# A change to a kernel

A Trainium2 kernel in raw Bass. Each change is traced through the code before it is run; then its result is given, and at the end why.

## The inputs

From the reference program:

~~~python
kernel_name = 'mk_audio_tower_d1_tok_aud1d512_r4_2ed2b3'
~~~

The reference program's inputs, by name, type and shape:

~~~text
x: float32 [64, 5000]
L0_tok_weight: float32 [16, 5000, 128]
L0_tok_bias: float32 [16, 128]
L0_tok_mask: float32 [5000, 128]
L0_attn_W_dq: float32 [128, 64]
L0_attn_W_uq: float32 [64, 128]
L0_attn_W_qr: float32 [64, 16]
L0_attn_W_dkv: float32 [128, 85]
L0_attn_W_ukv: float32 [85, 256]
L0_attn_W_kr: float32 [128, 16]
L0_attn_W_o: float32 [128, 128]
L0_attn_q_ln_g: float32 [64]
L0_attn_q_ln_b: float32 [64]
L0_attn_kv_ln_g: float32 [85]
L0_attn_kv_ln_b: float32 [85]
L0_ffn_gate_w: float32 [64, 128]
L0_ffn_w1: float32 [64, 128, 64]
L0_ffn_w3: float32 [64, 128, 64]
L0_ffn_w2: float32 [64, 64, 128]
L0_ffn_sw1: float32 [128, 128]
L0_ffn_sw3: float32 [128, 128]
L0_ffn_sw2: float32 [128, 128]
~~~

## The kernel

This version passes the check below. Parts that the changes do not touch are left out, as marked.

~~~python
import math
from contextlib import ExitStack
from itertools import islice
import numpy as np
import concourse.bass as bass
from concourse import mybir
ALU = mybir.AluOpType
ACT = mybir.ActivationFunctionType
AX = mybir.AxisListType
F32 = mybir.dt.float32
BF16 = mybir.dt.bfloat16
U32 = mybir.dt.uint32
I32 = mybir.dt.int32
P = 128
B, S, G, D = 64, 16, 5000, 128
NCH = 2 * B * (S // 2) // P
GC = G // P
GREM = G - GC * P
UC = GC // 3
UNITS = 6
RING = 2 * UNITS
NH, DH, R = 8, 16, 2
DK = DH + R
QP, KVP, RD = D // 2, 2 * D // 3, D // 8
E, H = 64, 64
SLOTS, SLOTS2 = 64, 32
NCH1 = 5
DIRECT = NCH - 2
ROWS = (E * SLOTS, E * SLOTS2)
PAIRS = E // 2
PG = 4
GROUPS1, GROUPS = ROWS[0] // (PG * P), sum(ROWS) // (PG * P)
ROUTE_SCALE = 2.5
CAP = 256
GATHERED_EARLY = 4
WREM = 16
LEAD = 3
SCATTERED = {4: (0,), 5: (1,), 6: (2, 3), 7: (4,)}
HELD = 4
POOL_SHARE = (3, 3)
VECTOR_SHARE = (2, 1, 1, 1, 1)
EPS = 1e-5
NEG = -3.0e38
SCALE = 1.0 / math.sqrt(DK)
FAR = 100000.0
C_ID, C_IOTA, C_COS, C_SIN, C_PAR, C_W = 0, 128, 192, 208, 224, 226
C_QKV = 2 * P
M_BEFORE, M_UPTO, M_SAME, M_W = 0, P, 2 * P, 3 * P
def EXPERTS(g):
    slots = SLOTS if g < GROUPS1 else SLOTS2
    count = PG * P // slots
    return (g if g < GROUPS1 else g - GROUPS1) * count, count, slots
def X_BANK(i):
    return (0, 3, 4, 6, 0)[i]
def T_BANK(g):
    return 2 if g < GROUPS1 else (0, 2)[g % 2]
def U_BANK(g):
    return 5 if g == 1 else 1 if g < GROUPS1 else (1, 5)[g % 2]
def M_BANK(g):
    return 4 if g < GROUPS1 else (3, 4)[g % 2]
def Y_BANK(g):
    return 7 if g < GROUPS1 else (7, 6)[g % 2]
def A_BANK(j):
    return {NCH - 2: 0, NCH - 1: 5}.get(j, 6)
def MASK_BANK(t):
    return (5, 7, 2)[t]
def SPLIT(t):
    return HELD + (2, 2, 4)[t]
def QUARTER(t, n):
    edges = (0, HELD, SPLIT(t), 10, UC)
    return edges[n], edges[n + 1]
def MID_TILE(g):
    return g % 2 + (0 if g < GROUPS1 else 2)
def shape_constants():
    c = np.zeros((P, C_W), np.float32)
    c[:, C_ID:C_ID + P] = np.eye(P)
    c[:, C_IOTA:C_IOTA + E] = np.arange(E)
    c[:, C_COS:C_COS + S] = np.cos(np.arange(S))
    c[:, C_SIN:C_SIN + S] = np.sin(np.arange(S))
    c[:, C_PAR:C_PAR + 2] = np.arange(P)[:, None] // SLOTS == np.arange(2)[None]
    return c
def order_masks():
    half, batch = np.arange(P) // B, np.arange(P) % B
    m = np.zeros((P, M_W), np.float32)
    m[:, M_BEFORE:M_BEFORE + P] = batch[:, None] < batch[None, :]
    m[:, M_UPTO:M_UPTO + P] = batch[:, None] <= batch[None, :]
    m[:, M_SAME:M_SAME + P] = batch[:, None] * 2 + half[:, None] < batch[None, :] * 2 + half[None, :]
    return m
def tower_kernel(nc, x, tok_w, tok_b, tok_mask, W_dq, W_uq, W_qr, W_dkv, W_ukv, W_kr, W_o,
                 q_ln_g, q_ln_b, kv_ln_g, kv_ln_b, gate_w, w1, w3, w2, sw1, sw3, sw2, consts, masks, out):
    with ExitStack() as ctx:
        def sb(name, shape, dt=F32):
            return ctx.enter_context(nc.sbuf_tensor(name, shape, dt))
        def sem(name):
            return ctx.enter_context(nc.semaphore(name))
        xs_dram, ys_dram = ([nc.dram_tensor(f"expert_{name}_{r + 1}", (ROWS[r], D), F32, kind="Internal").ap()
                             for r in range(2)] for name in ("inputs", "outputs"))
        bank = [ctx.enter_context(nc.psum_tensor(f"bank{i}", [P, 512], F32)) for i in range(8)]
# ... lines 99 to 105 left out
        ltri = sb("ltri", [P, P], BF16)
        ones = sb("ones", [P, P], BF16)
        wproj = sb("wproj", [P, QP + KVP])
        wuq = sb("wuq", [P, D])
        wukv = sb("wukv", [P, 2 * D])
        lnp = sb("lnp", [P, 4])
        woT = sb("woT", [P, D])
        gwT = sb("gwT", [P, E])
        rope_in = sb("rope_in", [P, 2, RD])
        wkr = sb("wkr", [P, S, R, NH])
        wqr = sb("wqr", [P, S, R, NH])
        half = sb("half", [P, 2])
        shift = sb("shift", [P, 2])
        offset = sb("offset", [P, 2])
        hres = sb("hres", [P, NCH, D])
        xf = sb("xf", [P, NCH, D])
        xfT = sb("xfT", [P, NCH * P])
        xnT = sb("xnT", [P, P])
        oT = sb("oT", [P, P])
        stats = sb("stats", [P, 4, 6])
        warm = sb("warm", [P, 1])
        mv = sb("mv", [P, 4, 2])
        rstd = sb("rstd", [P, 4])
        qkn = sb("qkn", [P, QP + KVP])
        cqT = sb("cqT", [P, P])
        ckvT = sb("ckvT", [P, P])
# ... lines 132 to 139 left out
        topi = sb("topi", [P, NCH, 8], U32)
# ... lines 141 to 145 left out
        rank = sb("rank", [P, 2])
        slot = sb("slot", [P, NCH, 2])
# ... lines 148 to 150 left out
        def ring_view(a, n):
            return ring[:, a:a + n]
# ... lines 153 to 177 left out
        def far(j):
            return bank[A_BANK(j)][:, 2 * P:2 * P + 2]
        def raw(j):
            return bank[A_BANK(j)][:, 0:(2 * j + 2) * NH]
        def o_raw(j):
            return bank[A_BANK(j)][:, P:P + D]
        more = [bank[1][:, 0:2 * D], bank[1][:, 2 * D:4 * D], bank[4][:]]
        query = bank[3][:, C_QKV:C_QKV + D].rearrange("p (h d) -> p h d", d=DH)
        query_rope = bank[3][:, C_QKV + D:C_QKV + D + RD].rearrange("p (r h) -> p h r", r=R)
        ident = cst[:, C_ID:C_ID + P]
        iota = cst[:, C_IOTA:C_IOTA + E]
        s_x, s_cst, s_rem, s_mrem = sem("x_in"), sem("cst_in"), sem("rem_in"), sem("mrem_in")
        s_pw, s_qw, s_tw, s_sw = sem("proj_w_in"), sem("qkv_w_in"), sem("turned_w_in"), sem("shared_w_in")
        s_mask = [sem(f"mask_in{t}") for t in range(3)]
        s_ring = [sem(f"ring_in{i}") for i in range(RING)]
        s_w13, s_w2 = sem("w13_in"), sem("w2_in")
        s_xs = [sem(f"xs_in{i}") for i in range(GROUPS // 2)]
        s_ones, s_onesx, s_ltri, s_zsrc, s_zero = (sem("ones_set"), sem("ones_row_set"), sem("ltri_set"),
                                                   sem("zero_source"), [sem("slots_zeroed_1"), sem("slots_zeroed_2")])
        s_xTp, s_xTs, s_wTp, s_wT, s_rope = (sem("x_transposed"), sem("xT_copied"), sem("w_transposed"),
                                             sem("wT_copied"), sem("rope_turned"))
        s_masked, s_pmask, s_remm, s_tok = sem("piece_masked"), sem("unit_masked_pool"), sem("rem_masked"), sem("third_summed")
        s_held = sem("mask_held")
        s_hres = sem("h_kept")
        s_var_h, s_var_qk, s_var_h2 = sem("variance_h"), sem("variance_qk"), sem("variance_h2")
        s_rstd_h, s_rstd_qk, s_rstd_h2 = sem("rstd_h"), sem("rstd_qk"), sem("rstd_h2")
        s_off = sem("norm_offset")
        s_xn, s_xnT, s_xnTs, s_proj = sem("xn"), sem("xn_transposed"), sem("xnT_copied"), sem("projected")
        s_qkn, s_qkT, s_qkTs, s_qkv, s_kv = (sem("qk_normed"), sem("qk_transposed"), sem("qkT_copied"), sem("qkv"),
                                             sem("qkv_copied"))
        s_prod, s_v = sem("keys_times_query"), sem("values")
        s_sc, s_p, s_o, s_oT, s_oTs, s_att = (sem("scores"), sem("probs"), sem("heads"), sem("o_transposed"),
                                              sem("oT_copied"), sem("attended"))
        s_xf, s_xfT, s_xfTs, s_gate = sem("xf"), sem("xf_transposed"), sem("xfT_copied"), sem("gate_logits")
        s_sel, s_rank, s_slot, s_scat = (sem("selected"), sem("ranked"), sem("slots"),
                                                  [sem("scattered_1"), sem("scattered_2")])
        s_top, s_exp, s_gidx = sem("top2"), sem("top2_exp"), sem("gather_slots")
# ... lines 215 to 228 left out
        s_dve, s_pool = sem("vector_chain"), sem("gpsimd_chain")
        tw = tok_w[:, 0:GC * P, :].rearrange("e (p c) n -> e p (c n)", c=GC)
        tm = tok_mask[0:GC * P, :].rearrange("(p c) n -> p (c n)", c=GC)
        def both(j, t, a, b):
            r = (j % 2) * UNITS + 2 * t
            return ring[:, r * UC * D:(r + 2) * UC * D].rearrange("p (u f) -> p u f", u=2)[:, :, a * D:b * D]
        def unit(j, q, a=0, b=UC):
            r = (j % 2) * UNITS + q
            return ring[:, (r * UC + a) * D:(r * UC + b) * D]
        block = ctx.enter_context(nc.Block())
        @block.sync
        def _(sp):
            for j in range(NCH):
                for q in range(UNITS):
# ... lines 243 to 256 left out
                    if j == 1 and q == UNITS - 1:
                        sp.dma_start(wproj[:, 0:QP], W_dq).then_inc(s_pw, 16)
                        sp.dma_start(wproj[:, QP:QP + KVP], W_dkv).then_inc(s_pw, 16)
                        sp.dma_start(rope_in[:, 0, :], W_kr).then_inc(s_pw, 16)
                        sp.dma_start(rope_in[0:QP, 1, :], W_qr).then_inc(s_pw, 16)
                        sp.dma_start(wuq[0:QP, :], W_uq).then_inc(s_qw, 16)
                        sp.dma_start(wukv[0:KVP, :], W_ukv).then_inc(s_qw, 16)
                        for i, (v, n) in enumerate(((q_ln_g, QP), (q_ln_b, QP), (kv_ln_g, KVP), (kv_ln_b, KVP))):
                            sp.dma_start(lnp[0:n, i:i + 1], v.rearrange("(n a) -> n a", a=1)).then_inc(s_qw, 16)
# ... lines 266 to 272 left out
            def load_w2(par, rows, pairs):
                a, b = rows
                sp.dma_start(w2p[64 * par + a:64 * par + b, pairs[0]:pairs[1]],
                             w2[par + 2 * pairs[0]:2 * pairs[1]:2, a:b].rearrange("i h d -> h i d")).then_inc(s_w2, 16)
# ... lines 277 to 279 left out
            def load_slots(r, i):
                t = 8 * i - (PG * GROUPS1 if r else 0)
                sp.dma_start(xs[:, 8 * i:8 * i + 8, :],
                             xs_dram[r][P * t:P * (t + 8), :].rearrange("(i p) d -> p i d", p=P)).then_inc(s_xs[i], 16)
            def store_group(g):
                r, t = (0, PG * g) if g < GROUPS1 else (1, PG * (g - GROUPS1))
                sp.wait_ge(s_ys, g + 1)
                sp.dma_start(ys_dram[r][P * t:P * (t + PG), :].rearrange("(i p) d -> p i d", p=P),
                             ys[:, PG * g:PG * g + PG, :]).then_inc(s_yout[r], 16)
# ... lines 289 to 304 left out
            def write_out():
                for i in range(NCH // 2):
                    sp.wait_ge(s_fin, 2 * i + 2)
                    for par in range(2):
                        sp.dma_start(out[:, 4 * i + par:4 * i + 4:2, :],
                                     fin[64 * par:64 * par + 64, 2 * i:2 * i + 2, :]).then_inc(s_out, 16)
# ... lines 311 to 321 left out
        def _(pool):
# ... lines 323 to 328 left out
            def root(s_var, n, a, b, s_rstd):
                pool.wait_ge(s_var, n)
                pool.tensor_tensor(rstd[:, a:b], mv[:, a:b, 1], half[:, 0:b - a], ALU.pow).then_inc(s_rstd, 1)
            pieces = iter([(j, q) for j in range(NCH) for q in range(UNITS)])
            def mask_pieces(n):
                for j, q in islice(pieces, n):
                    pool.wait_ge(s_ring[(j % 2) * UNITS + q], 16 * (j // 2 + 1))
                    if j == 0:
                        pool.wait_ge(s_mask[q // 2], 16)
                    m = (q // 2) * UC
                    pool.tensor_tensor(unit(j, q, SPLIT(q // 2), UC), unit(j, q, SPLIT(q // 2), UC), mask[:, (m + SPLIT(q // 2)) * D:(m + UC) * D],
                                       ALU.mult).then_inc(s_pmask, 1)
            def root_h(j):
                root(s_var_h, j + 1, 0, 1, s_rstd_h)
            def root_qk(j):
                root(s_var_qk, j + 1, 1, 3, s_rstd_qk)
            def root_h2(j):
                root(s_var_h2, j + 1, 3, 4, s_rstd_h2)
            def scatter(j):
                if j == 0:
                    pool.wait_ge(s_zero[0], 32)
                if j == NCH1:
                    pool.wait_ge(s_zero[1], 16)
                pool.wait_ge(s_slot, j + 1)
                for k in range(2):
                    pool.indirect_dma_start(
                        out=xs_dram[j // NCH1], out_offset=bass.IndirectOffsetOnAxis(ap=s_idx[:, j, k:k + 1], axis=0),
                        in_=xf[:, j, :], in_offset=None, bounds_check=ROWS[j // NCH1] - 1, oob_is_err=False).then_inc(s_scat[j // NCH1], 16)
            for c in range(NCH):
                b, d = c - 2, c - 3
# ... lines 359 to 368 left out
            def mid(g):
                pool.wait_ge(s_sil, g + 1)
                if g >= 2:
                    pool.wait_ge(s_t2, g - 1)
                pool.tensor_tensor(hm[g % 2].rearrange("p i (a h) -> p i a h", a=2),
                                   sil[g % 2].rearrange("p i (a h) -> p i a h", a=1).to_broadcast([P, PG, 2, H]),
                                   gt[g % 2].rearrange("p i (a h) -> p i a h", a=2), ALU.mult).then_inc(s_hm, 1)
            pool.wait_ge(s_held, 4)
            pool.wait_ge(s_masked, 6)
# ... lines 378 to 397 left out
            def gather(j):
                r = j // NCH1
                for k in range(2):
                    pool.indirect_dma_start(
                        out=yg[:, 2 * j + k, :], out_offset=None, in_=ys_dram[r],
                        in_offset=bass.IndirectOffsetOnAxis(ap=g_idx[:, j, k:k + 1], axis=0),
                        bounds_check=ROWS[r] - 1, oob_is_err=False).then_inc(s_yg[j], 16)
            pool.wait_ge(s_gidx, 2)
            pool.wait_ge(s_yout[0], 16 * GROUPS1)
# ... lines 407 to 415 left out
        def _(act):
            act.dma_start(cst[:], consts).then_inc(s_cst, 16)
            def hold_mask(t):
                act.wait_ge(s_mask[t], 16)
                act.copy(bank[MASK_BANK(t)][:], mask[:, t * UC * D:(t * UC + HELD) * D]).then_inc(s_held, 1)
            hold_mask(0)
            hold_mask(1)
            for i in range(5):
                act.wait_ge(s_xTp, i + 1)
                w = min(8, GC - 8 * i) * B
                act.copy(xT[:, 512 * i:512 * i + w], bank[X_BANK(i)][:, 0:w]).then_inc(s_xTs, 1)
            act.wait_ge(s_onesx, 1)
            act.copy(xrem[0:GREM, :], bank[X_BANK(4)][0:GREM, 448:512]).then_inc(s_xTs, 1)
            hold_mask(2)
            act.wait_ge(s_xTs, 6)
            for t in range(3):
                last = act.copy(more[t], mask[:, (t * UC + HELD) * D:(t * UC + SPLIT(t)) * D])
            last.then_inc(s_held, 1)
            def keep_h(j):
                act.wait_ge(s_tok, 3 * j + 3)
                act.copy(hres[:, j, :], bank[0][:, 0:D]).then_inc(s_hres, 1)
            offsets = [0]
            def norm(out, v, i):
                act.mul(offset[:, i:i + 1], shift[:, i:i + 1], rstd[:, 3 * i:3 * i + 1]).then_inc(s_off, 1)
                offsets[0] += 1
                act.wait_ge(s_off, offsets[0])
                return act.activation(out, v, ACT.Identity, bias=offset[:, i:i + 1], scale=rstd[:, 3 * i:3 * i + 1])
            def norm_h(j):
                act.wait_ge(s_rstd_h, j + 1)
                if j >= 1:
                    act.wait_ge(s_qkT, j)
                norm(xn, hres[:, j, :], 0).then_inc(s_xn, 1)
            def norm_xf(j):
                act.wait_ge(s_rstd_h2, j + 1)
                norm(xf[:, j, :], hres[:, j, :], 1).then_inc(s_xf, 1)
            def copy_xnT(j):
                act.wait_ge(s_xnT, j + 1)
                act.copy(xnT[:], bank[3][:, 0:P]).then_inc(s_xnTs, 1)
            def copy_qkv(j):
                turned_qk(j)
                heads_k(j)
                heads_v(j)
            def turned_qk(j):
                act.wait_ge(s_qkT, j + 1)
                act.activation(cqT[0:QP, :], bank[3][0:QP, 0:P], ACT.Identity, bias=lnp[0:QP, 1:2], scale=lnp[0:QP, 0:1])
                act.activation(ckvT[0:KVP, :], bank[3][0:KVP, P:2 * P], ACT.Identity,
                               bias=lnp[0:KVP, 3:4], scale=lnp[0:KVP, 2:3]).then_inc(s_qkTs, 1)
            def heads_k(j):
                act.wait_ge(s_qkv, j + 1)
                act.copy(kcat[:, 2 * j:2 * j + 2, :, DH:DK].rearrange("p a h r -> p a r h"),
                         bank[3][:, C_QKV + D + RD:C_QKV + D + 3 * RD].rearrange("p (a r h) -> p a r h", a=2, r=R))
                if j >= DIRECT:
                    act.copy(qcat[:, :, 0:DH], query)
                    act.copy(qcat[:, :, DH:DK], query_rope)
                act.copy(kcat[:, 2 * j:2 * j + 2, :, 0:DH],
                         bank[3][:, 0:2 * D].rearrange("p (a h d) -> p a h d", a=2, d=DH)).then_inc(s_kv, 1)
            def heads_v(j):
                act.wait_ge(s_v, j + 1)
                act.copy(vcat[:, :, 2 * j:2 * j + 2].rearrange("p f a -> p a f"),
                         bank[3][:, 0:2 * D].rearrange("p (a f) -> p a f", a=2)).then_inc(s_kv, 1)
            def probs(j):
                n = 2 * j + 2
                act.wait_ge(s_sc, j + 1)
                act.activation(raw(j), sc[:, 0:n * NH], ACT.Exp, scale=SCALE).then_inc(s_p, 1)
            def copy_oT(j):
                act.wait_ge(s_oT, j + 1)
                act.copy(oT[:], bank[A_BANK(j)][:, 0:P]).then_inc(s_oTs, 1)
            def copy_xfT(j):
                act.wait_ge(s_xfT, j + 1)
                act.copy(xfT[:, P * j:P * j + P], bank[A_BANK(j)][:, 256:384]).then_inc(s_xfTs, 1)
            for c in range(NCH):
                a, b, d = c - 1, c - 2, c - 3
                if c == 2:
                    act.wait_ge(s_qw, 16 * 6)
                if c == 2:
                    act.wait_ge(s_wTp, 1)
                    act.copy(woT[:], bank[6][:, 0:D]).then_inc(s_wT, 1)
                    act.copy(gwT[:], bank[6][:, D:D + E]).then_inc(s_wT, 1)
                if a >= 0:
                    keep_h(a)
                if c == 3:
                    act.wait_ge(s_zsrc, 1)
                    for i in range(2):
                        act.dma_start(xs_dram[0].rearrange("(p r) d -> p (r d)", p=P)[:, 2048 * i:2048 * (i + 1)],
                                      zeros).then_inc(s_zero[0], 16)
                if c == 5:
                    act.dma_start(xs_dram[1].rearrange("(p r) d -> p (r d)", p=P), zeros).then_inc(s_zero[1], 16)
                if d >= 0:
                    copy_oT(d)
                if b >= 0:
                    copy_xnT(b)
                if d >= 0:
                    norm_xf(d)
                    copy_xfT(d)
                if b >= 0:
                    copy_qkv(b)
                if c == NCH - 1:
                    norm_h(a)
                    copy_xnT(a)
                if b >= 0:
                    probs(b)
                if 0 <= a < NCH - 2:
                    norm_h(a)
            def copy_xsT(g):
                act.wait_ge(s_t1, g + 1)
                if g >= 2:
                    act.wait_ge(s_m1, g - 1)
                act.copy(xsT[g % 2], bank[T_BANK(g)][:]).then_inc(s_xsT, 1)
            def silu(g):
                act.wait_ge(s_m1, g + 1)
                if g >= 2:
                    act.wait_ge(s_hm, g - 1)
                both = bank[U_BANK(g)][:].rearrange("p (i f) -> p i f", f=2 * H)
                if g < GROUPS1:
                    for par in range(2):
                        act.activation(gt[g % 2][:, :, H * par:H * par + H], both[:, :, H:2 * H], ACT.Identity,
                                       scale=cst[:, C_PAR + par:C_PAR + par + 1])
                act.activation(sil[g % 2], both[:, :, 0:H], ACT.Silu).then_inc(s_sil, 1)
            def copy_midT(g):
                act.wait_ge(s_t2, g + 1)
                if g >= 2:
                    act.wait_ge(s_m2, g - 1)
                act.copy(hT[g % 2], bank[M_BANK(g)][:]).then_inc(s_hT, 1)
            def copy_y(g):
                act.wait_ge(s_m2, g + 1)
                act.copy(ys[:, PG * g:PG * g + PG, :], bank[Y_BANK(g)][:].rearrange("p (i d) -> p i d", d=D)).then_inc(s_ys, 1)
            def silu_shared(i):
                act.wait_ge(s_sh1, i + 1)
                if i == 1:
                    act.wait_ge(s_shs, 1)
                act.activation(ssil, bank[1][:], ACT.Silu).then_inc(s_ssil, 1)
            def score_exp(first, last):
                act.wait_ge(s_top, last)
                act.activation(ew[:, 0, first:last], top[:, first:last, 0:2], ACT.Exp, scale=-1.0).then_inc(s_exp, 1)
            j, k, l = NCH - 3, NCH - 2, NCH - 1
            keep_h(l)
            score_exp(0, NCH1)
            turned_qk(k)
            norm_h(l)
            heads_k(k)
            copy_oT(j)
            heads_v(k)
            copy_xsT(0)
            copy_xnT(l)
            copy_xsT(1)
            probs(k)
            silu(0)
            turned_qk(l)
            norm_xf(j)
            silu(1)
            copy_xsT(2)
            copy_xfT(j)
            heads_k(l)
            heads_v(l)
            copy_midT(0)
            copy_xsT(3)
            silu(2)
            copy_oT(k)
            copy_midT(1)
            copy_y(0)
# ... lines 576 to 621 left out
            with act.If(full == 1):
                with act.Fori(0, PAIRS) as i:
                    for j in range(NCH):
# ... lines 625 to 627 left out
                        act.wait_ge(s_ft, i * NCH + (j + 1))
                        act.copy(f_midT, bank[1][:, 0:P]).then_inc(s_fT, 1)
        @block.tensor
        def _(pe):
            pe.wait_ge(s_cst, 16)
            pe.wait_ge(s_x, 16)
            for c in range(GC):
# ... lines 635 to 637 left out
                if c % 8 == 7:
                    last.then_inc(s_xTp, 1)
            pe.transpose(bank[X_BANK(4)][0:GREM, 448:512], xst[:, GC * P:G], ident[0:B, 0:B]).then_inc(s_xTp, 1)
            pe.wait_ge(s_xTs, 6)
            def sum_genes(j, n):
# ... lines 643 to 649 left out
                if n == 0 and j >= 1:
                    pe.wait_ge(s_hres, j)
                for c in range(a, b):
                    for par in range(2):
# ... lines 654 to 664 left out
            def turn_xn(j):
                pe.wait_ge(s_xn, j + 1)
                if j >= 1:
                    pe.wait_ge(s_kv, 2 * j)
                if 1 <= j <= DIRECT:
                    pe.wait_ge(s_prod, j)
                pe.transpose(bank[3][:, 0:P], xn, ident).then_inc(s_xnT, 1)
            def project(j):
                pe.wait_ge(s_xnTs, j + 1)
                pe.matmul(bank[3][:, C_QKV:C_QKV + QP + KVP], xnT[:], wproj[:], start=True, stop=True).then_inc(s_proj, 1)
            def turn_qk(j):
                pe.wait_ge(s_qkn, j + 1)
                pe.transpose(bank[3][0:QP, 0:P], qkn[:, 0:QP], ident)
                pe.transpose(bank[3][0:KVP, P:2 * P], qkn[:, QP:], ident).then_inc(s_qkT, 1)
            def qkv(j):
                pe.wait_ge(s_qkTs, j + 1)
# ... lines 681 to 689 left out
                for par in range(2):
                    for hf in range(2):
                        last = pe.matmul(bank[3][64 * hf:64 * hf + 64, D * par:D * par + D],
                                         ckvT[0:KVP, 64 * par:64 * par + 64], wukv[0:KVP, 0:D], start=True, stop=True)
                last.then_inc(s_qkv, 1)
            def values(j):
                pe.wait_ge(s_kv, 2 * j + 1)
                for par in range(2):
                    for hf in range(2):
                        last = pe.matmul(bank[3][64 * hf:64 * hf + 64, D * par:D * par + D],
                                         ckvT[0:KVP, 64 * par:64 * par + 64], wukv[0:KVP, D:2 * D], start=True, stop=True)
                last.then_inc(s_v, 1)
            def turn_o(j):
                pe.wait_ge(s_o, j + 1)
                if 1 <= j < NCH - 2:
                    pe.wait_ge(s_slot, j)
                pe.transpose(bank[A_BANK(j)][:, 0:P], o[:], ident).then_inc(s_oT, 1)
            def attend(j):
                pe.wait_ge(s_oTs, j + 1)
                pe.matmul(bank[A_BANK(j)][:, P:P + D], oT[:], woT[:], start=True, stop=True).then_inc(s_att, 1)
            def turn_xf(j):
                pe.wait_ge(s_xf, j + 1)
                pe.transpose(bank[A_BANK(j)][:, 256:384], xf[:, j, :], ident).then_inc(s_xfT, 1)
            def gate(j):
                pe.wait_ge(s_xfTs, j + 1)
                pe.matmul(bank[A_BANK(j)][:, 384:384 + E], xfT[:, P * j:P * j + P], gwT[:], start=True, stop=True).then_inc(s_gate, 1)
            def rank_tokens(j):
                pe.wait_ge(s_sel, j + 1)
                pe.wait_ge(s_top, j + 1)
                first = 0 if j < NCH1 else NCH1
                last = pe.matmul(bank[A_BANK(j)][:, 448:448 + E], ltri[:], msel[:, j], start=True, stop=(j == first))
                for i in range(first, j):
                    last = pe.matmul(bank[A_BANK(j)][:, 448:448 + E], ones[:], msel[:, i], start=False, stop=(i == j - 1))
                last.then_inc(s_rank, 1)
            for c in range(NCH):
                b, d = c - 2, c - 3
                if c == 2:
                    pe.wait_ge(s_tw, 32)
                    pe.transpose(bank[6][:, 0:D], wo, ident)
                    pe.transpose(bank[6][:, D:D + E], gw[0:E, :], ident[0:E, 0:E]).then_inc(s_wTp, 1)
                    pe.wait_ge(s_wT, 2)
                    pe.wait_ge(s_ltri, 1)
# ... lines 732 to 766 left out
            def turn_xs(g):
                if g % 2 == 0:
                    pe.wait_ge(s_xs[g // 2], 16)
                if g >= 1:
                    pe.wait_ge(s_xsT, g if g <= GROUPS1 else g - 1)
                for i in range(PG):
                    last = pe.transpose(bank[T_BANK(g)][:, i * P:(i + 1) * P], xs[:, PG * g + i, :], ident)
                last.then_inc(s_t1, 1)
# ... lines 775 to 791 left out
            def turn_mid(g):
                pe.wait_ge(s_hm, g + 1)
                if g >= 1:
                    pe.wait_ge(s_hT, g if g <= GROUPS1 else g - 1)
                if g == GROUPS1:
                    pe.wait_ge(s_kv, 2 * NCH)
                for i in range(PG):
                    last = pe.transpose(bank[M_BANK(g)][:, i * P:(i + 1) * P], hm[MID_TILE(g)][:, i, :], ident)
                last.then_inc(s_t2, 1)
# ... lines 801 to 905 left out
            with pe.If(full == 1):
# ... lines 907 to 915 left out
                with pe.Fori(0, PAIRS) as i:
                    for j in range(NCH):
                        pe.wait_ge(s_facc, i * NCH + (j + 1))
                        pe.matmul(bank[0][:, 0:4 * H], xfT[:, P * j:P * j + P],
                                  w13[:].rearrange("p e a h -> p (e a h)")[:, bass.ds(i * (4 * H), 4 * H)],
                                  start=True, stop=True).then_inc(s_f1, 1)
                        pe.wait_ge(s_fmid, i * NCH + (j + 1))
                        pe.transpose(bank[1][:, 0:P], f_mid, ident).then_inc(s_ft, 1)
                        pe.wait_ge(s_fT, i * NCH + (j + 1))
                        pe.matmul(bank[2][:, 0:D], f_midT, w2p[:].rearrange("p i d -> p (i d)")[:, bass.ds(i * D, D)],
                                  start=True, stop=True).then_inc(s_f2, 1)
        @block.vector
        def _(dve):
            chain = [0]
            def mark(ins):
                chain[0] += 1
                ins.then_inc(s_dve, 1)
            def marked():
                dve.wait_ge(s_dve, chain[0])
            def then(ins):
                mark(ins)
                marked()
            dve.memset(ones[:], 1.0).then_inc(s_ones, 1)
            dve.memset(xrem[0:GREM + 1, :], 1.0).then_inc(s_onesx, 1)
            def turn_rope():
                dve.wait_ge(s_cst, 16)
                dve.wait_ge(s_pw, 64)
                for n, w, wr in ((P, wkr, 0), (QP, wqr, 1)):
# ... lines 944 to 956 left out
                    dve.tensor_tensor(w[0:n, :, 0, :], w[0:n, :, 0, :], tmp, ALU.subtract)
                    dve.tensor_tensor(w[0:n, :, 1, :], w[0:n, :, 1, :], tmp2, ALU.add).then_inc(s_rope, 1)
            pieces = iter([(j, t, held) for j in range(NCH) for t in range(3) for held in (1, 0)])
            def mask_pieces(n):
                for j, t, held in islice(pieces, n):
                    a, b = (0, HELD) if held else (HELD, SPLIT(t))
                    if held:
                        for q in (2 * t, 2 * t + 1):
                            dve.wait_ge(s_ring[(j % 2) * UNITS + q], 16 * (j // 2 + 1))
                        if j == 0:
                            dve.wait_ge(s_held, t + 1)
                            dve.wait_ge(s_mask[t], 16)
                        m = bank[MASK_BANK(t)][:]
                    elif j == 0:
                        m = mask[:, (t * UC + a) * D:(t * UC + b) * D]
                    else:
                        dve.wait_ge(s_held, 4)
                        m = more[t]
                    dve.tensor_tensor(both(j, t, a, b), both(j, t, a, b),
                                      m.rearrange("p (u f) -> p u f", u=1).to_broadcast([P, 2, (b - a) * D]),
                                      ALU.mult).then_inc(s_masked, 1)
            def aggregate(a, b, s_var):
                for i in range(a, b):
                    mark(dve.bn_aggr(mv[:, i, :], stats[:, i, :]))
                marked()
                if i in (0, 3):
                    dve.tensor_scalar(shift[:, i // 3:i // 3 + 1], mv[:, i, 0:1], -1.0, None, ALU.mult)
                dve.tensor_scalar(mv[:, a:b, 1], mv[:, a:b, 1], EPS, None, ALU.add).then_inc(s_var, 1)
            def norm(out, v, i):
                return dve.tensor_scalar(out, v, mv[:, i, 0:1], rstd[:, i:i + 1], ALU.subtract, ALU.mult)
            def over_keys(q, n):
                return q.rearrange("p (a h) d -> p a h d", a=1).to_broadcast([P, n, NH, q.shape[2]])
            def scores(j):
                n, f = 2 * j + 2, NH * DK
                dve.wait_ge(s_kv, 2 * j + 2 if j < DIRECT else 2 * j + 1)
                keys, pr = kcat[:, 0:n], prod[:, 0:n * f].rearrange("p (s h d) -> p s h d", h=NH, d=DK)
                if j < DIRECT:
                    main, turned = query, query_rope
                else:
                    main, turned = qcat[:, :, 0:DH], qcat[:, :, DH:DK]
                mark(dve.tensor_tensor(pr[:, :, :, 0:DH], keys[:, :, :, 0:DH], over_keys(main, n), ALU.mult))
                dve.tensor_tensor(pr[:, :, :, DH:DK], keys[:, :, :, DH:DK], over_keys(turned, n), ALU.mult).then_inc(s_prod, 1)
                dve.wait_ge(s_prod, j + 1)
                marked()
                if j == NCH - 1:
                    dve.wait_ge(s_sil, 2)
                then(dve.tensor_reduce(raw(j).rearrange("p (h s) -> p s h", h=NH),
                                       prod[:, 0:n * f].rearrange("p (s h d) -> p s h d", h=NH, d=DK), AX.X, ALU.add))
                then(dve.memset(raw(j)[0:64].rearrange("p (h s) -> p h s", h=NH)[:, :, n - 1:n], NEG))
            def less_max(j):
                n = 2 * j + 2
                sv = raw(j).rearrange("p (h s) -> p h s", h=NH)
                then(dve.tensor_reduce(mx[:, 0, :], sv, AX.X, ALU.max))
                dve.tensor_tensor(sc[:, 0:n * NH].rearrange("p (h s) -> p h s", h=NH), sv,
                                  mx[:, 0, :].rearrange("p (h a) -> p h a", a=1).to_broadcast([P, NH, n]),
                                  ALU.subtract).then_inc(s_sc, 1)
            def weigh_values(j):
                n = 2 * j + 2
                dve.wait_ge(s_p, j + 1)
                dve.wait_ge(s_kv, 2 * j + 2)
                mark(dve.tensor_reduce(mx[:, 1, :], raw(j).rearrange("p (h s) -> p h s", h=NH), AX.X, ALU.add))
                then(dve.tensor_tensor(prod[:, 0:n * D].rearrange("p (h d s) -> p h d s", d=DH, s=n),
                                       vcat[:, :, 0:n].rearrange("p (h d) s -> p h d s", d=DH),
                                       raw(j).rearrange("p (h a s) -> p h a s", h=NH, a=1).to_broadcast([P, NH, DH, n]),
                                       ALU.mult))
                mark(dve.reciprocal(mx[:, 2, :], mx[:, 1, :]))
            def sum_heads(j):
                n = 2 * j + 2
                then(dve.tensor_reduce(o_raw(j), prod[:, 0:n * D].rearrange("p (f s) -> p f s", f=D), AX.X, ALU.add))
                dve.tensor_tensor(o[:].rearrange("p (h d) -> p h d", d=DH), o_raw(j).rearrange("p (h d) -> p h d", d=DH),
                                  mx[:, 2, :].rearrange("p (h a) -> p h a", a=1).to_broadcast([P, NH, DH]), ALU.mult).then_inc(s_o, 1)
            def heads(j):
                weigh_values(j)
                sum_heads(j)
            def stats_h(j):
                dve.wait_ge(s_hres, j + 1)
                then(dve.bn_stats(stats[:, 0, :], hres[:, j, :]))
                aggregate(0, 1, s_var_h)
            def stats_qk(j):
                dve.wait_ge(s_proj, j + 1)
                mark(dve.bn_stats(stats[:, 1, :], bank[3][:, C_QKV:C_QKV + QP]))
                mark(dve.bn_stats(stats[:, 2, :], bank[3][:, C_QKV + QP:C_QKV + QP + KVP]))
                marked()
                aggregate(1, 3, s_var_qk)
            def norm_qk(j):
                dve.wait_ge(s_rstd_qk, j + 1)
                norm(qkn[:, 0:QP], bank[3][:, C_QKV:C_QKV + QP], 1)
                norm(qkn[:, QP:], bank[3][:, C_QKV + QP:C_QKV + QP + KVP], 2).then_inc(s_qkn, 1)
            def add_attended(j):
                dve.wait_ge(s_att, j + 1)
                then(dve.tensor_tensor(hres[:, j, :], hres[:, j, :], bank[A_BANK(j)][:, P:P + D], ALU.add))
                then(dve.bn_stats(stats[:, 3, :], hres[:, j, :]))
                aggregate(3, 4, s_var_h2)
            def choose(j):
                dve.wait_ge(s_gate, j + 1)
                logits = bank[A_BANK(j)][:, 384:384 + E]
                then(dve.max(top[:, j, :], logits))
                dve.tensor_scalar(msel[:, j], logits, top[:, j, 1:2], None, ALU.is_ge).then_inc(s_sel, 1)
                dve.max_index(topi[:, j, :], top[:, j, :], logits).then_inc(s_top, 1)
            def place(j):
                dve.wait_ge(s_rank, j + 1)
                dve.wait_ge(s_top, j + 1)
                for k in range(2):
                    mark(dve.scalar_tensor_tensor(rjunk[:, k], iota, topi[:, j, k:k + 1], bank[A_BANK(j)][:, 448:448 + E],
                                                  ALU.is_equal, ALU.mult, accum_out=rank[:, k:k + 1]))
                marked()
                slots = float(SLOTS if j < NCH1 else SLOTS2)
                for k in range(2):
                    mark(dve.tensor_scalar(slot[:, j, k:k + 1], topi[:, j, k:k + 1], slots, rank[:, k:k + 1], ALU.mult, ALU.add))
                mark(dve.tensor_scalar(far(j), rank[:], slots, FAR, ALU.is_ge, ALU.mult))
                marked()
                dve.tensor_tensor(s_idx[:, j, :], slot[:, j, :], far(j), ALU.add).then_inc(s_slot, 1)
            def gather_slots(r, first, last):
                dve.tensor_scalar(g_idx[:, first:last], slot[:, first:last], float(ROWS[r] - 1), None, ALU.min).then_inc(s_gidx, 1)
            mask_pieces(LEAD)
            for c in range(NCH):
                a, b, d = c - 1, c - 2, c - 3
                mask_pieces(VECTOR_SHARE[0])
                if d >= 0:
                    add_attended(d)
                if b >= 0:
                    stats_qk(b)
                if c == 1:
                    turn_rope()
                mask_pieces(VECTOR_SHARE[1])
                if c == 0:
                    dve.wait_ge(s_rem, 32)
                    dve.wait_ge(s_mrem, 16)
                    dve.tensor_tensor(wrem[0:GREM], wrem[0:GREM],
                                      mrem[0:GREM, :].rearrange("p (a n) -> p a n", a=1).to_broadcast([GREM, S, D]),
                                      ALU.mult).then_inc(s_remm, 1)
                if b >= 0:
                    norm_qk(b)
                mask_pieces(VECTOR_SHARE[2])
                if d >= 0:
                    choose(d)
                mask_pieces(VECTOR_SHARE[3])
                if d >= 0:
                    place(d)
                if a >= 0:
                    stats_h(a)
                if b >= 0:
                    scores(b)
                mask_pieces(VECTOR_SHARE[4])
                if b >= 0:
                    less_max(b)
                if b >= 0 and c < NCH - 1:
                    heads(b)
            def shared_mid(i):
                dve.wait_ge(s_ssil, i + 1)
                dve.tensor_tensor(shs, ssil, bank[5][:], ALU.mult).then_inc(s_shs, 1)
            def add_shared(i):
                dve.wait_ge(s_sh2, i + 1)
                hv = hres[:, 4 * i:4 * i + 4, :].rearrange("p j d -> p (j d)")
                dve.tensor_tensor(hv, hv, bank[7][:], ALU.add).then_inc(s_shared, 1)
            def mid(g):
                slots = EXPERTS(g)[2]
                dve.wait_ge(s_sil, g + 1)
                dve.wait_ge(s_t2, g - 1)
                for r in range(P // slots):
                    rows, half = slice(slots * r, slots * (r + 1)), r % 2 * H
                    last = dve.tensor_tensor(hm[MID_TILE(g)][rows, :, half:half + H], sil[g % 2][rows],
                                             bank[U_BANK(g)][rows].rearrange("p (i f) -> p i f", f=2 * H)[:, :, H:2 * H], ALU.mult)
                last.then_inc(s_hm, 1)
            def weights(first, last):
                n = slice(first, last)
                dve.wait_ge(s_exp, 1 if first == 0 else 2)
                then(dve.tensor_scalar(ew[:, 1, n], ew[:, 0, n], 1.0, None, ALU.add))
                then(dve.reciprocal(ew[:, 2, n], ew[:, 1, n]))
                then(dve.scalar_tensor_tensor(ew[:, 0, n, 0], ew[:, 2, n, 0], 1e-20, ew[:, 2, n, 1], ALU.add, ALU.add))
                then(dve.reciprocal(ew[:, 0, n, 1], ew[:, 0, n, 0]))
                for i in range(2):
                    mark(dve.scalar_tensor_tensor(wts[:, n, i], ew[:, 2, n, i], ROUTE_SCALE, ew[:, 0, n, 1], ALU.mult, ALU.mult))
                marked()
            def combine(j):
                dve.wait_ge(s_yg[j], 32)
                dve.wait_ge(s_shared, j // 4 + 1)
                then(dve.scalar_tensor_tensor(fin[:, j, :], yg[:, 2 * j, :], wts[:, j, 0:1], hres[:, j, :], ALU.mult, ALU.add))
                dve.scalar_tensor_tensor(fin[:, j, :], yg[:, 2 * j + 1, :], wts[:, j, 1:2], fin[:, j, :],
                                         ALU.mult, ALU.add).then_inc(s_fin, 1)
            j, k, l = NCH - 3, NCH - 2, NCH - 1
            stats_qk(k)
            stats_h(l)
            norm_qk(k)
            heads(j)
            scores(k)
            less_max(k)
            stats_qk(l)
            add_attended(j)
            norm_qk(l)
            heads(k)
            scores(l)
            less_max(l)
            choose(j)
            add_attended(k)
            heads(l)
            place(j)
            choose(k)
            add_attended(l)
            place(k)
            gather_slots(0, 0, NCH1)
            weights(0, NCH1)
# ... lines 1159 to 1167 left out
            then(dve.scalar_tensor_tensor(flag[:, 0:1], flag[:, 1:2], float(SLOTS // SLOTS2), flag[:, 0:1], ALU.mult, ALU.max))
            dve.tensor_scalar(flag_i[:], flag[:, 0:1], float(SLOTS), None, ALU.is_gt).then_inc(s_flag, 1)
            dve.wait_ge(s_hmz, 2)
            dve.wait_ge(s_hm, GROUPS1)
# ... lines 1172 to 1181 left out
            with dve.If(full == 1):
                dve.wait_ge(s_fm, 16)
                mark(dve.tensor_copy(m_bf, m_in))
                for j in range(NCH):
                    then(dve.tensor_scalar(pick, iota, topi[:, j, 0:1], None, ALU.is_equal))
                    dve.scalar_tensor_tensor(sel_bf[:, j, :], iota, topi[:, j, 1:2], pick, ALU.is_equal, ALU.add).then_inc(s_fsel, 1)
                    dve.wait_ge(s_fsel, j + 1)
                for j in range(NCH):
# ... lines 1190 to 1197 left out
                    dve.wait_ge(s_fpos, j + 1)
                    dve.scalar_tensor_tensor(gates[:, j, :], bank[6][:, 0:E], float(CAP), pick, ALU.is_lt, ALU.mult).then_inc(s_fgate, 1)
                dve.wait_ge(s_out, 16 * NCH)
                dve.wait_ge(s_fgate, NCH)
                dve.tensor_copy(fin[:], hres[:]).then_inc(s_facc, 1)
                with dve.Fori(0, PAIRS) as i:
                    for j in range(NCH):
                        dve.wait_ge(s_fsil, i * NCH + (j + 1))
                        dve.tensor_tensor(f_mid.rearrange("p (a h) -> p a h", h=H), f_sil,
                                          bank[0][:, 0:4 * H].rearrange("p (a f) -> p a f", a=2)[:, :, H:2 * H],
                                          ALU.mult).then_inc(s_fg, 1)
                        dve.wait_ge(s_fg, i * NCH + (j + 1))
                        gj = gates[:, j, bass.ds(i * 2, 2)].rearrange("p (a b) -> p a b", b=1)
                        dve.tensor_tensor(f_mid.rearrange("p (a h) -> p a h", h=H), f_mid.rearrange("p (a h) -> p a h", h=H),
                                          gj.to_broadcast([P, 2, H]), ALU.mult).then_inc(s_fmid, 1)
                        dve.wait_ge(s_f2, i * NCH + (j + 1))
                        dve.tensor_tensor(fin[:, j, :], fin[:, j, :], bank[2][:, 0:D], ALU.add).then_inc(s_facc, 1)
_INS = ['x', 'L0_tok_weight', 'L0_tok_bias', 'L0_tok_mask', 'L0_attn_W_dq', 'L0_attn_W_uq', 'L0_attn_W_qr', 'L0_attn_W_dkv',
        'L0_attn_W_ukv', 'L0_attn_W_kr', 'L0_attn_W_o', 'L0_attn_q_ln_g', 'L0_attn_q_ln_b', 'L0_attn_kv_ln_g',
        'L0_attn_kv_ln_b', 'L0_ffn_gate_w', 'L0_ffn_w1', 'L0_ffn_w3', 'L0_ffn_w2', 'L0_ffn_sw1', 'L0_ffn_sw3', 'L0_ffn_sw2']
_OUTS = [((B, S, D), 'float32')]
def kernel(**inputs):
# ... lines 1220 to 1225 left out
    for name in _INS:
        a = _np.ascontiguousarray(inputs[name])
        arrays[f"in_{name}_dram"] = a
        args.append(nc.dram_tensor(f"in_{name}_dram", a.shape, _mybir.dt.from_np(a.dtype), kind="ExternalInput").ap())
    for name, c in (("consts_dram", shape_constants()), ("masks_dram", order_masks())):
        arrays[name] = c
        args.append(nc.dram_tensor(name, c.shape, _mybir.dt.from_np(c.dtype), kind="ExternalInput").ap())
    for i, (shape, dtype) in enumerate(_OUTS):
        dt = _mybir.dt.from_np(_np.dtype(dtype))
        args.append(nc.dram_tensor(f"out_{i}_dram", shape, dt, kind="ExternalOutput").ap())
# ... lines 1236 to 1240 left out
~~~

## The check

Each version is built for the chip and then run in the instruction-level simulator with its race detector on. The run must end, and the outputs must be finite and agree with the reference within bounds. A version can fail by a data race, a semaphore race, a deadlock, NaN or inf, wrong values, a read of memory that it has not written, or a refusal by the build. The simulator fills memory that was never written with NaN and refuses most reads of bytes that still belong to an earlier tile.

## Change 1, to the kernel above

~~~diff
--- before.py
+++ after.py
@@ -115,8 +115,8 @@
         wkr = sb("wkr", [P, S, R, NH])
         wqr = sb("wqr", [P, S, R, NH])
         half = sb("half", [P, 2])
-        shift = sb("shift", [P, 2])
-        offset = sb("offset", [P, 2])
+        shift = sb("shift", [P, 4])
+        offset = sb("offset", [P, 4])
         hres = sb("hres", [P, NCH, D])
         xf = sb("xf", [P, NCH, D])
         xfT = sb("xfT", [P, NCH * P])
@@ -198,7 +198,7 @@
                                              sem("wT_copied"), sem("rope_turned"))
         s_masked, s_pmask, s_remm, s_tok = sem("piece_masked"), sem("unit_masked_pool"), sem("rem_masked"), sem("third_summed")
         s_held = sem("mask_held")
-        s_hres = sem("h_kept")
+        s_hres, s_kept = sem("h_kept"), sem("attended_kept")
         s_var_h, s_var_qk, s_var_h2 = sem("variance_h"), sem("variance_qk"), sem("variance_h2")
         s_rstd_h, s_rstd_qk, s_rstd_h2 = sem("rstd_h"), sem("rstd_qk"), sem("rstd_h2")
         s_off = sem("norm_offset")
@@ -436,18 +436,30 @@
                 act.copy(hres[:, j, :], bank[0][:, 0:D]).then_inc(s_hres, 1)
             offsets = [0]
             def norm(out, v, i):
-                act.mul(offset[:, i:i + 1], shift[:, i:i + 1], rstd[:, 3 * i:3 * i + 1]).then_inc(s_off, 1)
+                act.mul(offset[:, i:i + 1], shift[:, i:i + 1], rstd[:, i:i + 1]).then_inc(s_off, 1)
                 offsets[0] += 1
                 act.wait_ge(s_off, offsets[0])
-                return act.activation(out, v, ACT.Identity, bias=offset[:, i:i + 1], scale=rstd[:, 3 * i:3 * i + 1])
+                return act.activation(out, v, ACT.Identity, bias=offset[:, i:i + 1], scale=rstd[:, i:i + 1])
+            def norm_qk(j):
+                act.wait_ge(s_rstd_qk, j + 1)
+                for i in (1, 2):
+                    act.mul(offset[:, i:i + 1], shift[:, i:i + 1], rstd[:, i:i + 1]).then_inc(s_off, 1)
+                offsets[0] += 2
+                act.wait_ge(s_off, offsets[0])
+                for i, (x, y) in ((1, (0, QP)), (2, (QP, QP + KVP))):
+                    last = act.activation(qkn[:, x:y], bank[3][:, C_QKV + x:C_QKV + y], ACT.Identity,
+                                          bias=offset[:, i:i + 1], scale=rstd[:, i:i + 1])
+                last.then_inc(s_qkn, 1)
             def norm_h(j):
                 act.wait_ge(s_rstd_h, j + 1)
                 if j >= 1:
                     act.wait_ge(s_qkT, j)
                 norm(xn, hres[:, j, :], 0).then_inc(s_xn, 1)
             def norm_xf(j):
+                act.wait_ge(s_att, j + 1)
+                act.copy(hres[:, j, :], bank[A_BANK(j)][:, P:P + D]).then_inc(s_kept, 1)
                 act.wait_ge(s_rstd_h2, j + 1)
-                norm(xf[:, j, :], hres[:, j, :], 1).then_inc(s_xf, 1)
+                norm(xf[:, j, :], bank[A_BANK(j)][:, P:P + D], 3).then_inc(s_xf, 1)
             def copy_xnT(j):
                 act.wait_ge(s_xnT, j + 1)
                 act.copy(xnT[:], bank[3][:, 0:P]).then_inc(s_xnTs, 1)
@@ -506,6 +518,9 @@
                     copy_xnT(b)
                 if d >= 0:
                     norm_xf(d)
+                if b >= 0:
+                    norm_qk(b)
+                if d >= 0:
                     copy_xfT(d)
                 if b >= 0:
                     copy_qkv(b)
@@ -550,8 +565,9 @@
             j, k, l = NCH - 3, NCH - 2, NCH - 1
             keep_h(l)
             score_exp(0, NCH1)
+            norm_qk(k)
+            norm_h(l)
             turned_qk(k)
-            norm_h(l)
             heads_k(k)
             copy_oT(j)
             heads_v(k)
@@ -560,6 +576,7 @@
             copy_xsT(1)
             probs(k)
             silu(0)
+            norm_qk(l)
             turned_qk(l)
             norm_xf(j)
             silu(1)
@@ -706,7 +723,9 @@
                 pe.transpose(bank[A_BANK(j)][:, 0:P], o[:], ident).then_inc(s_oT, 1)
             def attend(j):
                 pe.wait_ge(s_oTs, j + 1)
-                pe.matmul(bank[A_BANK(j)][:, P:P + D], oT[:], woT[:], start=True, stop=True).then_inc(s_att, 1)
+                pe.wait_ge(s_hres, j + 1)
+                pe.matmul(bank[A_BANK(j)][:, P:P + D], oT[:], woT[:], start=True, stop=False)
+                pe.matmul(bank[A_BANK(j)][:, P:P + D], ident, hres[:, j, :], start=False, stop=True).then_inc(s_att, 1)
             def turn_xf(j):
                 pe.wait_ge(s_xf, j + 1)
                 pe.transpose(bank[A_BANK(j)][:, 256:384], xf[:, j, :], ident).then_inc(s_xfT, 1)
@@ -979,11 +998,8 @@
                 for i in range(a, b):
                     mark(dve.bn_aggr(mv[:, i, :], stats[:, i, :]))
                 marked()
-                if i in (0, 3):
-                    dve.tensor_scalar(shift[:, i // 3:i // 3 + 1], mv[:, i, 0:1], -1.0, None, ALU.mult)
+                dve.tensor_scalar(shift[:, a:b], mv[:, a:b, 0], -1.0, None, ALU.mult)
                 dve.tensor_scalar(mv[:, a:b, 1], mv[:, a:b, 1], EPS, None, ALU.add).then_inc(s_var, 1)
-            def norm(out, v, i):
-                return dve.tensor_scalar(out, v, mv[:, i, 0:1], rstd[:, i:i + 1], ALU.subtract, ALU.mult)
             def over_keys(q, n):
                 return q.rearrange("p (a h) d -> p a h d", a=1).to_broadcast([P, n, NH, q.shape[2]])
             def scores(j):
@@ -1038,14 +1054,9 @@
                 mark(dve.bn_stats(stats[:, 2, :], bank[3][:, C_QKV + QP:C_QKV + QP + KVP]))
                 marked()
                 aggregate(1, 3, s_var_qk)
-            def norm_qk(j):
-                dve.wait_ge(s_rstd_qk, j + 1)
-                norm(qkn[:, 0:QP], bank[3][:, C_QKV:C_QKV + QP], 1)
-                norm(qkn[:, QP:], bank[3][:, C_QKV + QP:C_QKV + QP + KVP], 2).then_inc(s_qkn, 1)
             def add_attended(j):
                 dve.wait_ge(s_att, j + 1)
-                then(dve.tensor_tensor(hres[:, j, :], hres[:, j, :], bank[A_BANK(j)][:, P:P + D], ALU.add))
-                then(dve.bn_stats(stats[:, 3, :], hres[:, j, :]))
+                then(dve.bn_stats(stats[:, 3, :], bank[A_BANK(j)][:, P:P + D]))
                 aggregate(3, 4, s_var_h2)
             def choose(j):
                 dve.wait_ge(s_gate, j + 1)
@@ -1061,8 +1072,7 @@
                                                   ALU.is_equal, ALU.mult, accum_out=rank[:, k:k + 1]))
                 marked()
                 slots = float(SLOTS if j < NCH1 else SLOTS2)
-                for k in range(2):
-                    mark(dve.tensor_scalar(slot[:, j, k:k + 1], topi[:, j, k:k + 1], slots, rank[:, k:k + 1], ALU.mult, ALU.add))
+                mark(dve.scalar_tensor_tensor(slot[:, j, :], topi[:, j, 0:2], slots, rank[:], ALU.mult, ALU.add))
                 mark(dve.tensor_scalar(far(j), rank[:], slots, FAR, ALU.is_ge, ALU.mult))
                 marked()
                 dve.tensor_tensor(s_idx[:, j, :], slot[:, j, :], far(j), ALU.add).then_inc(s_slot, 1)
@@ -1085,8 +1095,6 @@
                     dve.tensor_tensor(wrem[0:GREM], wrem[0:GREM],
                                       mrem[0:GREM, :].rearrange("p (a n) -> p a n", a=1).to_broadcast([GREM, S, D]),
                                       ALU.mult).then_inc(s_remm, 1)
-                if b >= 0:
-                    norm_qk(b)
                 mask_pieces(VECTOR_SHARE[2])
                 if d >= 0:
                     choose(d)
@@ -1107,6 +1115,7 @@
                 dve.tensor_tensor(shs, ssil, bank[5][:], ALU.mult).then_inc(s_shs, 1)
             def add_shared(i):
                 dve.wait_ge(s_sh2, i + 1)
+                dve.wait_ge(s_kept, 4 * i + 4)
                 hv = hres[:, 4 * i:4 * i + 4, :].rearrange("p j d -> p (j d)")
                 dve.tensor_tensor(hv, hv, bank[7][:], ALU.add).then_inc(s_shared, 1)
             def mid(g):
@@ -1137,13 +1146,11 @@
             j, k, l = NCH - 3, NCH - 2, NCH - 1
             stats_qk(k)
             stats_h(l)
-            norm_qk(k)
             heads(j)
             scores(k)
             less_max(k)
             stats_qk(l)
             add_attended(j)
-            norm_qk(l)
             heads(k)
             scores(l)
             less_max(l)
~~~

### Trace

1. The hunks, in order.
- `shift`, `offset` grow from [P, 2] to [P, 4].
- New semaphore `s_kept`.
- ACT `norm` uses `rstd[:, i]`. New ACT `norm_qk` writes `qkn` from bank 3. `norm_xf` copies bank `A_BANK(j)` into `hres` and normalises from that bank with index 3.
- The ACT loop places `norm_qk(b)` between `norm_xf(d)` and `copy_xfT(d)`.
- ACT tail: `norm_qk(k)`, `norm_h(l)`, `turned_qk(k)`; later `norm_qk(l)` before `turned_qk(l)`.
- PE `attend` waits on `s_hres` and adds `hres` through an identity matmul.
- DVE `aggregate` fills `shift[:, a:b]`; `norm` and the DVE `norm_qk` go.
- `add_attended` takes statistics from PSUM and no longer writes `hres`.
- `place` forms both slots in one instruction.
- `add_shared` waits on `s_kept`; the calls of DVE `norm_qk` go.

2. Indices and sizes. The columns are h = 0, q = 1, kv = 2, h2 = 3. `aggregate(0,1)`, `(1,3)` and `(3,4)` write shift columns 0, 1..2 and 3. `root` writes rstd columns 0, 1..2 and 3. `norm(xn, ..., 0)` and `norm(xf, ..., 3)` read those columns. Growth is 16 bytes per partition. `mv[:, a:b, 0]` and `shift[:, a:b]` are both [P, b-a]. No column is read under an old number in the printed lines.

3. Is shift complete before ACT reads it? The shift write carries no increment; the next DVE instruction increments `s_var`, Pool waits on it, and ACT waits on `s_rstd_*`. DVE is in order, and a drain separates its instructions. The later increment covers the earlier write; its reader is on another engine, not the next DVE operation.

4. Offset arithmetic. `norm_qk` issues two `act.mul` with one `s_off` increment each, adds 2 to `offsets[0]`, then waits. If one earlier `norm` ran, the wait is 3, which only both increments can reach. Only ACT increments `s_off`, and it waits before each following group. The result is v*rstd - mean*rstd, equal to the removed (v - mean)*rstd.

5. Reuse of `qkn` and shift columns 1..2. For j = 1, `norm_qk(1)` needs `s_rstd_qk` 2, from `stats_qk(1)`, behind `s_proj` 2. `project(1)` needs `xnTs`, hence `turn_xn(1)`, whose xn comes from `norm_h(1)` after `s_qkT` 1. Thus `turn_qk(0)` has read `qkn`. The same chain puts `norm_qk(0)` before DVE rewrites the shift columns. For j = 7, `norm_h(7)` waits `s_qkT` 7, so the chain holds.

6. Bank 3 during ACT `norm_qk(b)`. It reads columns 256 onward after DVE statistics finished. PE's `turn_qk` waits `s_qkn` j+1, incremented by the second activation. A DVE reader there is `scores(j)` for j < 6, and `turn_xn(j+1)` waits on `s_prod`. For j = 6 DVE uses `qcat`. Closed.

7. Accumulation in `attend`. The first matmul has `start=True, stop=False`, the second `start=False, stop=True`, adjacent on PE on the same [128, 128] fp32 columns. The bits are cleared by the first and set where it writes, so the second adds. ident.T @ hres is hres. Both SBUF operands are fp32. For j = 6 the bank is 0, used by `sum_genes` earlier; `keep_h(7)` precedes the tail's `copy_oT(6)` on ACT, so the last h has left it.

8. Can `hres` be overwritten before its readers? The copy into `hres[:, j, :]` waits `s_att` j+1, carried by the second matmul, the PE reader. DVE's `stats_h(j)` precedes `heads(j)`, which feeds `s_o`, `oT` and `s_att`. ACT's `norm_h(j)` feeds the same chain through xn. All earlier readers are ordered.

9. Later readers of `hres`. `add_shared(0)` waits `s_kept` 4 and `add_shared(1)` waits 8, with one increment per `norm_xf(j)`, eight in all. `combine` reads after `s_shared`. The `full` branch copies `hres` on DVE after `s_out`, later still. No printed reader bypasses the wait.

10. Bank A is now read by `norm_xf`. Could PE overwrite the attended columns first? `turn_xf(j)` writes 256:384 only after `s_xf`, carried by the activation that reads 128:256. `gate` and `rank_tokens` follow. For loop tokens, the next `raw` writer in bank 6, `scores(b)`, stands after `place(d)` on DVE.

11. Two engines read bank A together. After `s_att`, DVE runs `dve.bn_stats(stats[:, 3, :], bank[A_BANK(j)][:, P:P + D])` while ACT runs `act.copy(hres[:, j, :], bank[A_BANK(j)][:, P:P + D])`. Nothing orders these. The Trainium skill's PSUM page says ScalarE and VectorE reading one bank and quadrant together collide on silicon. As byte accesses both are reads, so there is no conflicting write. Whether the check's detector counts read against read is not settled by the printed lines. This stays open as the main risk for B. The later ACT activation waits `s_rstd_h2`, after the DVE statistics, and is clear.

12. Loop deadlock, c = 3: b = 1, d = 0. ACT: `keep_h(2)`, `copy_oT(0)`, `copy_xnT(1)`, `norm_xf(0)`, `norm_qk(1)`, `copy_xfT(0)`. DVE: `add_attended(0)`, `stats_qk(1)`, then `choose(0)`. `norm_xf(0)` needs `s_att` 1, available through `copy_oT(0)`. `norm_qk(1)` needs `project(1)`, fed by the already issued `copy_xnT(1)`. A cycle would close if PE put `gate(0)` before `project(1)`. That PE order and Pool's root order are left out; no printed line shows a cycle.

13. Tail. ACT `norm_qk(6)` needs `stats_qk(6)`, first on DVE. It precedes `norm_h(7)`, whose `s_qkT` 7 wait needs `turn_qk(6)`, so that order resolves. `norm_qk(7)` comes after `probs(6)`; DVE reaches `stats_qk(7)` after `less_max(6)` without needing anything later from ACT. `norm_xf(5)` needs `add_attended(5)`, fed by the earlier `copy_oT(5)`. `silu(1)` then frees the `s_sil` 2 wait in `scores(7)`. The chain advances.

14. `place`. `slot[:, j, :]`, `topi[:, j, 0:2]` and `rank[:]` are all [P, 2]. The value is topi*slots + rank, as before, in SBUF on DVE. `marked()` before it covers the accumulator outputs in `rank`, and `marked()` after it covers `s_idx`. Index values are at most 4096 or so, exact in fp32.

15. Weighing. Values, counters and buffer reuse close. The riskiest new access is the paired read in step 11: it has no ordering, but also no write between the two; the new `hres` write beside it closes with `s_att` and `s_kept`. Hidden PE order is a smaller doubt. The forecast is a pass, with a bank conflict as the likeliest alternative.

Verdict before the run: it passes the check (chance of passing: 66 in 100).

### Result

The version failed with a data race.

~~~text
PsumBankConflict: PSUM bank conflict (core 0): Activation READ(bank6) and the earlier DVE READ(bank6) both use PSUM bank 6, partitions 0-31, and nothing orders them: the earlier instruction is DVE instruction #64 and engine Activation is only synchronized with DVE instructions through #61.
Prior Instruction I-2874 : DVE BNStats wait:S[attended]>=1 out=[dt.float32@stats_set+18:[[24, 128], [1, 6]]] in=[dt.float32@bank6_set+128:[[512, 128], [1, 128]]]  update:S[vector_chain]++1
Current Instruction I-596 : ACT TensorCopy wait:S[attended]>=1 out=[dt.float32@hres_set:[[1024, 128], [1, 128]]] in=[dt.float32@bank6_set+128:[[512, 128], [1, 128]]]  update:S[attended_kept]++1
~~~

## Trying a fix

Step 11 found this pair. DVE #64 is `bn_stats` in `add_attended`; ACT's `hres` copy has the same `s_att` 1 wait on bank 6, but is synchronized with DVE only through #61. The copy must follow the statistics, which the existing `s_rstd_h2` wait supplies.

~~~diff
--- before.py
+++ after.py
@@ -458,6 +458,6 @@
             def norm_xf(j):
                 act.wait_ge(s_att, j + 1)
+                act.wait_ge(s_rstd_h2, j + 1)
                 act.copy(hres[:, j, :], bank[A_BANK(j)][:, P:P + D]).then_inc(s_kept, 1)
-                act.wait_ge(s_rstd_h2, j + 1)
                 norm(xf[:, j, :], bank[A_BANK(j)][:, P:P + D], 3).then_inc(s_xf, 1)
             def copy_xnT(j):
~~~

`s_rstd_h2` j+1 follows `s_var_h2` j+1, hence `bn_stats(j)`, so both ACT reads now follow DVE. PE still waits for `s_xf`, after the copy. No count changes and no new wait appears; the next DVE access to those banks needs `s_gate`. What stays open is the left-out PE order: `gate(d)` before `project(b)` would deadlock against the new place of `norm_qk(b)`. A pass is likelier. Chance of passing: 77 in 100.

The patched version passed the check.

The run confirms that the reordered `norm_xf` is accepted and that the open PE order causes no deadlock; it was not run on a chip. The patch cures the fault. The copy now also waits for Pool's `root`, more than the statistics require, which gives up the copy's overlap with it. The forecast's "the next DVE access to those banks needs `s_gate`" rests on left-out lines for token 7.

## Why change 1 failed

The Trainium skill's PSUM page rules that two engines may not be in one bank and quadrant together, reads against reads included. A chip would be harmed where the two reads meet in time: the page reports a collision error and mostly wrong data for colliding readers. This kernel's own overlap on a chip is not run. In the passing kernel only DVE read the attended columns, and `norm_xf` read `hres` from SBUF behind `s_rstd_h2`.

The trace in hindsight. Step 11 found the exact pair and cited the right page, then left it open: "Whether the check's detector counts read against read is not settled by the printed lines." Step 15 discounted it with "no write between the two", assuming that a race needs a write. The cited page already counts such a pair, and the result shows that the check reports it.

Step 3 reasons loosely. The skill says the drain is no data-visibility fence. The sounder ground is DVE's strict in-order queue, with the increment fired on completion of the later instruction. The patched version keeps these lines and passes, and `shift` relied on the same order before the change.

Step 14's bound of "4096 or so" is too low. `topi` is at most 63, so the product is at most 4032, but the rank added to it is not capped at the slot count, and `far(j)` adds 100000 to `s_idx` where the rank reaches that count. All these values stay far below 2^24, so they are exact in fp32 as the step says. Step 7's account of the accumulation agrees with the PSUM page. The PE order left open in step 12 led to no deadlock in the patched version.

To carry over. When a change makes a second engine read a PSUM bank and quadrant that another engine also reads, look for waits that order the two readers; on trn2 reads by two engines of one bank and quadrant at the same time already collide.
